# Two routed expert mixtures around a chunked gated linear-attention block

A Trainium2 kernel in Tile, and a series of changes to it. Each change is traced through the code, then its result is given.

The kernel sends four sequences of 512 tokens through a top-1 mixture of eight experts, a gated recurrent attention block, and the same mixture again; a flag that counts capacity overflow selects a dense fallback. `route` ranks tokens per expert, `scatter` writes normalised rows to DRAM by index, the `experts_*` functions run the two layers, and `combine` gathers rows back into `xs[b]` in place. `block` walks 16 pairs (four sequences by four head pairs), with chunk states in `cst`, decay rows in `pst`, and calls to `hook` that interleave mixture work. Long-lived data sit in two `stretch` tiles carved up by `held`, temporaries in tagged slots of `wk`, and matmul outputs in eight PSUM banks under four tags. Order comes from the dependencies of the traced accesses, plus explicit ones for the indexed DRAM rows.

## The inputs

The reference program's inputs, by name, type and shape:

~~~text
L0_attn_x: float32 [4, 512, 128]
L0_attn_ln_g: float32 [128]
L0_attn_ln_b: float32 [128]
L0_attn_mh_g: float32 [8, 64]
L0_attn_mh_b: float32 [8, 64]
L0_attn_W_up_l: float32 [256, 128]
L0_attn_b_up_l: float32 [256]
L0_attn_W_up_r: float32 [512, 128]
L0_attn_b_up_r: float32 [512]
L0_attn_W_down: float32 [128, 512]
L0_attn_b_down: float32 [128]
L0_attn_conv_w: float32 [4]
L0_attn_conv_b: float32 []
L0_attn_W_skip: float32 [512, 256]
L0_attn_b_skip: float32 [512]
L0_attn_W_i: float32 [8, 256]
L0_attn_b_i: float32 [8]
L0_attn_W_f: float32 [8, 256]
L0_attn_b_f: float32 [8]
L0_attn_W_o: float32 [512, 256]
L0_attn_b_o: float32 [512]
L0_attn_W_q: float32 [512, 256]
L0_attn_b_q: float32 [512]
L0_attn_W_k: float32 [512, 256]
L0_attn_b_k: float32 [512]
L0_attn_W_v: float32 [512, 256]
L0_attn_b_v: float32 [512]
L0_ffn_w_router: float32 [128, 8]
L0_ffn_w1: float32 [8, 128, 512]
L0_ffn_b1: float32 [8, 512]
L0_ffn_w2: float32 [8, 512, 128]
L0_ffn_b2: float32 [8, 128]
~~~

## The kernel

This version passes the check below.

~~~python
from contextlib import ExitStack
import concourse.bass as bass
import concourse.tile as tile
from concourse import mybir
from concourse._compat import with_exitstack
F32 = mybir.dt.float32
F32R = mybir.dt.float32r
BF16 = mybir.dt.bfloat16
I32 = mybir.dt.int32
AF = mybir.ActivationFunctionType
ALU = mybir.AluOpType
AX = mybir.AxisListType
B, S, D = 4, 512, 128
P = 128
NT = S // P
E, F = 8, 512
NF = F // P
H, HD = 8, 64
HID = H * HD
NC = HID // P
UP = 2 * D
NU = UP // P
K = 4
CAP = 15.0
EPS_LN, EPS_IN = 1e-5, 1e-6
MAGIC = 0x5F3759DF
C_B1, C_B2, C_BUPL, C_BSH = 0, 32, 40, 42
C_BUPR, C_BQ, C_BK, C_BSKIP, C_MHG, C_MHB = 50, 54, 58, 62, 66, 70
C_LNG, C_LNB, C_N = 74, 75, 76
R_BV, R_BO, R_BD, R_CW, R_CB, R_N = 0, 512, 1024, 1152, 1156, 1157
W_Q, W_K, W_SKIP, W_V, W_O, W_N = 0, 512, 1024, 1536, 2048, 2560
K_ID, K_U, K_REV, K_TOK = 0, P, 2 * P, 2 * P + E
K_WR, K_COL = 2 * P + E + 16, 2 * P + 2 * E + 16
A_C, A_R, A_V, A_O, A_N = 0, 256, 768, 1280, 1792
X_Q, X_K, X_SKIP, X_G, X_N = 0, 512, 1024, 1536, 1576
GF = 32
G_ROW, G_LEN, G_BIG = 64, 3, 256.0
BANKS = {"mm": 2, "at": 2, "nm": 2, "fm": 2}
BUFS = {
    "wa": 4, "w12": 2, "hT": 10, "yea": 2, "stg": 6, "xl": 4, "xe": 2, "xTa": 2, "yg": 4,
    "hf": 4, "hh": 5, "hl": 5, "w": 4, "k": 2, "q": 2, "qt": 2, "u": 2, "kt": 2, "r": 2,
    "xn": 2, "xc": 2, "dh": 4, "an": 2, "kw": 2, "dn": 2, "st": 2, "hsm": 2, "hv": 2, "hy": 2,
    "ha": 2, "hna": 2, "hnb": 2, "rst": 2, "rmv": 2, "rna": 2, "rnb": 2,
}
GROUPS = {"a": (4, 128), "b": (12, 320)}
@with_exitstack
def kernel_body(ctx, tc, t, out):
    nc = tc.nc
    V, A, G, PE = nc.vector, nc.scalar, nc.gpsimd, nc.tensor
    const = ctx.enter_context(tc.tile_pool(name="const", bufs=1))
    wk = ctx.enter_context(tc.tile_pool(name="wk", bufs=1))
    ps = ctx.enter_context(tc.tile_pool(name="ps", bufs=1, space=bass.MemoryType.PSUM))
    count = [0]
    def nm(s):
        count[0] += 1
        return f"{s}_{count[0]}"
    def psum(shape, tag):
        return ps.tile(shape, F32, tag=tag, name=nm("p" + tag), bufs=BANKS[tag])
    def sb(shape, tag, dtype=F32):
        return wk.tile(shape, dtype, tag=tag, name=nm(tag), bufs=BUFS.get(tag, 1))
    sizes = {
        F32: B * NT * D + K_COL + C_N + P + P + 8 + 4 * (3 * NT + NT * E // 2) + NC * D + R_N + 2 + 2 * NT * 2 * (HD + 1) + 2 + 4 * NC,
        F32R: 2 * A_N + 2 * NU * X_N + H * P + NC * P + S,
    }
    stretch = {d: const.tile([P, n], d, name=f"held{k}") for k, (d, n) in enumerate(sizes.items())}
    used = dict.fromkeys(sizes, 0)
    def held(shape, name, dtype=F32):
        n = 1
        for k in shape[1:]:
            n *= k
        c = used[dtype]
        used[dtype] += n
        assert used[dtype] <= sizes[dtype]
        d = stretch[dtype][0 : shape[0], c : c + n]
        if len(shape) == 3:
            d = d.rearrange("p (a b) -> p a b", a=shape[1])
        return d
    def load(name, shape, src):
        d = held(shape, name)
        nc.sync.dma_start(out=d, in_=src)
        return d
    def f32(ap):
        return ap.bitcast(F32)
    xs = [held([P, NT, D], f"x{b}") for b in range(B)]
    def load_x(b):
        nc.sync.dma_start(out=xs[b], in_=t["x"][b].rearrange("(i p) d -> p i d", p=P))
    load_x(0)
    kst = held([P, K_COL + C_N], "kst")
    nc.sync.dma_start(out=kst, in_=t["kst"])
    ident = kst[:, K_ID : K_ID + P]
    wr = kst[:, K_WR : K_WR + E]
    col = kst[:, K_COL : K_COL + C_N]
    rev = kst[:, K_REV : K_REV + E]
    tok = {"a": kst[:, K_TOK : K_TOK + 4], "b": kst[:, K_TOK + 4 : K_TOK + 16]}
    zero = sb([P, 512], "zero")
    G.memset(zero, 0.0)
    ones = held([P, P], "ones")
    G.memset(ones, 1.0)
    ustr = held([P, P // 2], "ustr").bitcast(BF16)
    V.tensor_copy(ustr, kst[:, K_U : K_U + P])
    onesb = held([P, P // 2], "onesb").bitcast(BF16)
    V.tensor_copy(onesb, ones)
    over = held([P, 8], "over")
    n_over = [0]
    scr, ysc = {}, {}
    for g, (n, C) in GROUPS.items():
        scr[g] = tc.dram_tile([E * C + n * P, D], F32, name=f"scr_{g}")
        ysc[g] = tc.dram_tile([E * C, D], F32, name=f"ysc_{g}")
    before = {g: [] for g in GROUPS}
    def raw(ins):
        return getattr(ins, "ins", ins)
    def after(ins, other):
        tc.add_manual_dep(
            ins, other.name,
            mybir.DependencyInfo(mybir.DependencyClass.Sync, mybir.DependencyReason.DATA),
            reason="rows of a mixture",
        )
    def clear(g):
        for r in range(0, E * GROUPS[g][1], 512):
            ins = nc.sync.dma_start(
                out=scr[g][r : r + 512].rearrange("(p q) d -> p (q d)", p=P), in_=zero
            )
            before[g].append(raw(ins))
    def gather(R, tile, rows, n):
        ins = raw(nc.sync.dma_start(
            out=tile, in_=scr[R["g"]][rows : rows + n * P].rearrange("(e p) d -> p e d", p=P)
        ))
        if not R["read"]:
            before[R["g"]] = []
        R["read"].append(ins)
        before[R["g"]].append(ins)
        for other in R["mine"]:
            after(ins, other)
        return ins
    clear("a")
    def rsqrt(y, v, shape, tag):
        a, b = sb(shape, tag + "na"), sb(shape, tag + "nb")
        V.tensor_scalar(y.bitcast(I32), v.bitcast(I32), 1, None, ALU.logical_shift_right)
        V.tensor_scalar(y.bitcast(I32), y.bitcast(I32), -1, MAGIC, ALU.mult, ALU.add)
        for _ in range(3):
            V.tensor_tensor(a, y, y, ALU.mult)
            V.scalar_tensor_tensor(b, a, -0.5, v, ALU.mult, ALU.mult)
            V.scalar_tensor_tensor(y, b, 1.5, y, ALU.add, ALU.mult)
    def product(p, terms):
        n = len(terms) * 3
        k = 0
        for lh, ll, rh, rl in terms:
            for l, r in ((lh, rh), (lh, rl), (ll, rh)):
                PE.matmul(p, l, r, start=(k == 0), stop=(k == n - 1))
                k += 1
    def split(h, l, w, eng=None):
        A.copy(h, w)
        (eng or G).tensor_tensor(l, w, f32(h), ALU.subtract)
    def choose(lg, n, wgt, oh):
        wide = [P, n, E]
        lgs, eq = sb(wide, "clg"), sb(wide, "ceq")
        mx, sm = sb([P, n, 1], "cmx"), sb([P, n, 1], "csm")
        fi = sb([P, n, 1], "cfi")
        V.tensor_copy(lgs, lg)
        V.tensor_reduce(mx, lgs, AX.X, ALU.max)
        V.tensor_tensor(eq, lgs, mx.to_broadcast(wide), ALU.is_equal)
        V.tensor_tensor(eq, eq, rev.unsqueeze(1).to_broadcast(wide), ALU.mult)
        V.tensor_reduce(fi, eq, AX.X, ALU.max)
        V.tensor_tensor(oh, eq, fi.to_broadcast(wide), ALU.is_equal)
        V.tensor_tensor(lgs, lgs, mx.to_broadcast(wide), ALU.subtract)
        A.activation(lgs, lgs, AF.Exp)
        V.tensor_reduce(sm, lgs, AX.X, ALU.add)
        V.tensor_scalar(sm, sm, 2.0, None, ALU.mult)
        V.reciprocal(wgt, sm)
        return fi
    chosen = {
        g: held([P, n * E // 2], f"oh{g}").bitcast(BF16).rearrange("p (n e) -> p n e", e=E)
        for g, (n, _) in GROUPS.items()
    }
    spots = {
        f"{g}{k}": [held([P, NT], f"{x}{g}{k}") for x in ("si", "gi", "wgt")]
        for g, (n, _) in GROUPS.items() for k in range(n // NT)
    }
    def group(g):
        return {"g": g, "mine": [], "read": [], "seqs": []}
    def route(b, R, tag="fm"):
        g, k = R["g"], len(R["seqs"])
        C = GROUPS[g][1]
        n, id_ = NT, f"{g}{k}"
        st, mv = sb([P, n, 6], "rst"), sb([P, n, 2], "rmv")
        xl = sb([P, n, D], "xl")
        x = xs[b]
        for j in range(n):
            V.bn_stats(st[:, j, :], x[:, j, :])
            V.bn_aggr(mv[:, j, :], st[:, j, :])
        va, rs = sb([P, n], "rva"), sb([P, n], "rrs")
        V.tensor_scalar(va, mv[:, :, 1], EPS_LN, None, ALU.add)
        rsqrt(rs, va, [P, n], "r")
        for j in range(n):
            V.tensor_scalar(
                xl[:, j, :], x[:, j, :], mv[:, j, 0:1], rs[:, j : j + 1],
                ALU.subtract, ALU.mult,
            )
        yield
        tp = psum([P, n, P], tag)
        for j in range(n):
            PE.transpose(tp[:, j, :], xl[:, j, :], ident)
        xT = sb([P, n, P], "rxT")
        A.copy(xT, tp)
        lg = psum([P, n, E], tag)
        for j in range(n):
            PE.matmul(lg[:, j, :], xT[:, j, :], wr, start=True, stop=True)
        oh = chosen[g]
        now = oh[:, k * n : (k + 1) * n, :]
        si, gi, wgt = spots[id_]
        si, gi, wgt = si.bitcast(I32), gi.bitcast(I32), wgt.unsqueeze(2)
        fi = choose(lg, n, wgt, now)
        yield
        wide = [P, n, E]
        t8, rk = sb(wide, "rt8"), sb([P, n, 1], "rrk")
        rp = psum(wide, tag)
        PE.matmul(rp, ustr, now, start=True, stop=False, skip_group_check=True)
        for j in range((k + 1) * n - 1):
            i = max(0, j + 1 - k * n)
            PE.matmul(
                rp[:, i:, :], onesb, oh[:, j : j + 1, :].to_broadcast([P, n - i, E]),
                start=False, stop=(i == n - 1), skip_group_check=True,
            )
        V.tensor_tensor(t8, rp, now, ALU.mult)
        V.tensor_reduce(rk, t8, AX.X, ALU.add)
        ec, pg = sb([P, n, 1], "rec"), sb([P, 1], "rpg")
        d, pos = sb([P, n, 1], "rd"), sb([P, n, 1], "rpos")
        V.tensor_scalar(ec, fi, -float(C), float(E * C), ALU.mult, ALU.add)
        V.tensor_tensor(pos, ec, rk, ALU.add)
        V.tensor_tensor(d, tok[g][:, k * n : (k + 1) * n].unsqueeze(2), pos, ALU.subtract)
        V.scalar_tensor_tensor(d, rk, float(C), d, ALU.is_ge, ALU.mult)
        V.tensor_tensor(si.unsqueeze(2), pos, d, ALU.add)
        V.scalar_tensor_tensor(gi.unsqueeze(2), rk, float(C - 1), ec, ALU.min, ALU.add)
        o = n_over[0]
        n_over[0] += 1
        V.tensor_reduce(pg, rk.rearrange("p n o -> p (n o)"), AX.X, ALU.max)
        V.tensor_scalar(over[:, o : o + 1], pg, float(C), None, ALU.is_ge)
        R["seqs"].append((b, si, gi, wgt, xl))
    def scatter(R, k, js=range(NT)):
        _, si, _, _, xl = R["seqs"][k]
        for j in js:
            ins = G.indirect_dma_start(
                out=scr[R["g"]],
                out_offset=bass.IndirectOffsetOnAxis(ap=si[:, j : j + 1], axis=0),
                in_=xl[:, j, :], in_offset=None,
            )
            ins = raw(ins)
            for other in R["mine"]:
                tc.declare_no_dep(ins, other, reason="distinct rows")
            for other in before[R["g"]]:
                after(ins, other)
            R["mine"].append(ins)
    def w_of(e, tile):
        nc.sync.dma_start(out=tile, in_=t["w12"][e])
        return tile[:, 0:F], tile[:, F:].rearrange("p (c d) -> p c d", d=D)
    def bias1(e, c):
        return col[:, C_B1 + e * NF + c : C_B1 + e * NF + c + 1]
    def fetch_a(then=None):
        ws = []
        for e in range(E):
            if e == E // 2 and then is not None:
                then()
            ws.append(w_of(e, sb([P, 2 * F], "wa")))
        return ws
    def experts_a(R, tags, ws, then=None):
        g, C = "a", GROUPS["a"][1]
        turn = [0]
        def bank(shape):
            turn[0] += 1
            return psum(shape, tags[turn[0] % len(tags)])
        b2 = sb([P, E, D], "b2")
        xes = []
        for e0 in range(0, E, 4):
            xe = sb([P, 4, D], "xe")
            xes.append(xe)
            ins = gather(R, xe, e0 * C, 4)
        with tc.issue_after(ins):
            nc.sync.dma_start(out=b2, in_=t["b2"].partition_broadcast(P))
            if then is not None:
                then()
        for e0 in range(0, E, 4):
            xe = xes[e0 // 4]
            tp = bank([P, 4, P])
            for k in range(4):
                PE.transpose(tp[:, k, :], xe[:, k, :], ident)
            xT = sb([P, 4, P], "xTa")
            A.copy(xT, tp)
            ye = sb([P, 4, D], "yea")
            yp = bank([P, 4, D])
            for k in range(4):
                e = e0 + k
                w1e, w2e = ws[e]
                hT = [sb([P, C], "hT") for c in range(NF)]
                hp = bank([P, NF, C])
                for c in range(NF):
                    PE.matmul(
                        hp[:, c, :], w1e[:, c * P : (c + 1) * P], xT[:, k, :],
                        start=True, stop=True,
                    )
                for c in range(NF):
                    if c < 2:
                        A.activation(hT[c], hp[:, c, :], AF.Relu, bias=bias1(e, c))
                    else:
                        V.tensor_scalar(hT[c], hp[:, c, :], bias1(e, c), 0.0, ALU.add, ALU.max)
                for c in range(NF):
                    PE.matmul(
                        yp[:, k, :], hT[c], w2e[:, c, :], start=(c == 0), stop=(c == NF - 1)
                    )
            V.tensor_tensor(ye, yp, b2[:, e0 : e0 + 4, :], ALU.add)
            nc.scalar.dma_start(
                out=ysc[g][e0 * C : (e0 + 4) * C].rearrange("(e p) d -> p e d", p=P), in_=ye
            )
    def experts_b(R):
        g, C = "b", GROUPS["b"][1]
        n = 2 * C // P
        parts = ((0, 3), (3, n))
        xT, yT, hs = {}, {}, {}
        def enter(q):
            xe = sb([P, n, D], "xe")
            gather(R, xe, 2 * q * C, n)
            xh, xl = sb([P, 2 * C], "xTh", F32R), sb([P, 2 * C], "xTl", F32R)
            for s0, s1 in parts:
                tp = psum([P, s1 - s0, P], "fm")
                for s in range(s0, s1):
                    PE.transpose(tp[:, s - s0, :], xe[:, s, :], ident)
                f = slice(s0 * P, s1 * P)
                tpf = tp.rearrange("p s t -> p (s t)")
                A.copy(xh[:, f], tpf)
                V.tensor_tensor(xl[:, f], tpf, f32(xh[:, f]), ALU.subtract)
            xT[q] = xh, xl
            yT[q] = sb([P, 2 * C], "yT")
        def first(e):
            q, k = divmod(e, 2)
            f = slice(k * C, (k + 1) * C)
            xh, xl = xT[q]
            w = sb([P, 2 * F], "w12")
            nc.sync.dma_start(out=w, in_=t["w12"][e])
            w1h, w1l = sb([P, F], "w1h", F32R), sb([P, F], "w1l", F32R)
            w2h, w2l = sb([P, F], "w2h", F32R), sb([P, F], "w2l", F32R)
            split(w1h, w1l, w[:, 0:F])
            split(w2h, w2l, w[:, F:], V)
            hs[e] = []
            for c in range(NF):
                cc = slice(c * P, (c + 1) * P)
                hp = psum([P, C], "fm")
                product(hp, [(w1h[:, cc], w1l[:, cc], xh[:, f], xl[:, f])])
                hf = sb([P, C], "hf")
                A.activation(hf, hp, AF.Relu, bias=bias1(e, c))
                hh, hl = sb([P, C], "hh", F32R), sb([P, C], "hl", F32R)
                V.tensor_copy(hh, hf)
                (V, G)[c % 2].tensor_tensor(hl, hf, f32(hh), ALU.subtract)
                hs[e].append((w2h[:, cc], w2l[:, cc], hh, hl))
        def second(e):
            q, k = divmod(e, 2)
            yp = psum([P, C], "fm")
            product(yp, hs[e])
            A.activation(
                yT[q][:, k * C : (k + 1) * C], yp, AF.Identity,
                bias=col[:, C_B2 + e : C_B2 + e + 1],
            )
        def leave(q):
            rows = slice(2 * q * C, 2 * (q + 1) * C)
            ye = sb([P, n, D], "ye")
            for s0, s1 in parts:
                tp = psum([P, s1 - s0, P], "fm")
                for s in range(s0, s1):
                    PE.transpose(tp[:, s - s0, :], yT[q][:, s * P : (s + 1) * P], ident)
                V.tensor_copy(ye[:, s0:s1, :], tp)
            nc.sync.dma_start(out=ysc[g][rows].rearrange("(s p) d -> p s d", p=P), in_=ye)
        enter(0)
        first(0)
        for e in range(E):
            if e + 1 < E:
                if (e + 1) % 2 == 0:
                    enter((e + 1) // 2)
                first(e + 1)
            second(e)
            if e % 2 == 1:
                leave(e // 2)
    def combine(R, k, js=range(NT), store=False):
        b, _, gi, wgt, _ = R["seqs"][k]
        for j in js:
            x = xs[b][:, j, :]
            yg = sb([P, D], "yg")
            G.indirect_dma_start(
                out=yg, out_offset=None, in_=ysc[R["g"]],
                in_offset=bass.IndirectOffsetOnAxis(ap=gi[:, j : j + 1], axis=0),
            )
            V.scalar_tensor_tensor(x, yg, wgt[:, j, :], x, ALU.mult, ALU.add)
            if store:
                nc.sync.dma_start(out=out[b, j * P : (j + 1) * P], in_=x)
    wah, wal = held([P, A_N], "wah", F32R), held([P, A_N], "wal", F32R)
    wxh, wxl = held([P, NU, X_N], "wxh", F32R), held([P, NU, X_N], "wxl", F32R)
    wd = held([P, NC, D], "wd")
    row = held([P, R_N], "row")
    selc, psel = held([P, H, P], "selc", F32R), held([P, NC, P], "psel", F32R)
    pst = held([P, S], "pst", F32R)
    bgate = held([H, 2], "bgate")
    cst = [held([P, NT, 2 * (HD + 1)], f"cst{k}") for k in range(2)]
    hb = held([P, 2 + NC], "hb")
    bk8 = held([P, NC], "bk8")
    bsk = held([P, NC], "bsk")
    mg8 = held([P, NC], "mg8")
    staged = {}
    def load_weights():
        nc.sync.dma_start(out=row, in_=t["rows"].partition_broadcast(P))
        def fetch(name, src, n=512):
            staged[name] = sb([P, n], "stg")
            nc.sync.dma_start(out=staged[name], in_=src)
        staged["up"] = sb([P, K - 1 + 2 * UP], "up")
        nc.sync.dma_start(out=staged["up"], in_=t["w_up"])
        fetch("right", t["w_up_r"])
        for w0 in (W_V, W_O):
            for u in range(NU):
                fetch((w0, u), t["w_proj"][u, :, w0 : w0 + HID])
        fetch("gate", t["w_gate"], NU * (X_N - X_G))
        nc.sync.dma_start(out=bgate, in_=t["gbias"])
        for q in range(4):
            fetch(q, t["sels"][:, q * 512 : (q + 1) * 512])
        for w0 in (W_K, W_Q, W_SKIP):
            for u in range(NU):
                fetch((w0, u), t["w_proj"][u, :, w0 : w0 + HID])
        nc.sync.dma_start(out=wd, in_=t["w_down"].rearrange("p (c d) -> p c d", d=D))
    def derive_weights():
        V.tensor_scalar(bgate, bgate, 1.0 / CAP, None, ALU.mult)
        for k in range(2):
            G.memset(cst[k], 0.0)
            G.memset(cst[k][0:HD, 0, HD : HD + 1], 1.0)
            G.memset(cst[k][HD:P, 0, 2 * HD + 1 : 2 * HD + 2], 1.0)
        lng, lnb = col[:, C_LNG : C_LNG + 1], col[:, C_LNB : C_LNB + 1]
        wul = staged["up"][:, 0 : K - 1 + UP]
        nat = staged["up"][:, K - 1 + UP :].rearrange("p (u d) -> p u d", d=D)
        wc = sb([P, UP], "wc")
        bsh = col[:, C_BSH : C_BSH + NU * K].rearrange("p (u k) -> p u k", k=K)
        bc = sb([P, NU], "bc")
        for m in range(K):
            tap = row[:, R_CW + m : R_CW + m + 1]
            if m == 0:
                V.tensor_scalar(wc, wul[:, 0:UP], tap, None, ALU.mult)
                V.tensor_scalar(
                    bc, bsh[:, :, 0], tap, row[:, R_CB : R_CB + 1], ALU.mult, ALU.add
                )
            else:
                V.scalar_tensor_tensor(wc, wul[:, m : m + UP], tap, wc, ALU.mult, ALU.add)
                V.scalar_tensor_tensor(bc, bsh[:, :, m], tap, bc, ALU.mult, ALU.add)
        wur = staged["right"]
        bp = psum([P, NU + NC + NU, 1], "mm")
        for u in range(NU):
            PE.matmul(bp[:, u, :], wc[:, u * P : (u + 1) * P], lnb, start=True, stop=True)
        for c in range(NC):
            PE.matmul(
                bp[:, NU + c, :], wur[:, c * P : (c + 1) * P], lnb, start=True, stop=True
            )
        for u in range(NU):
            PE.matmul(
                bp[:, NU + NC + u, :], wul[:, K - 1 + u * P : K - 1 + (u + 1) * P], lnb,
                start=True, stop=True,
            )
        bl = sb([P, NU], "bl")
        V.tensor_tensor(hb[:, 0:NU], bp[:, 0:NU, 0], bc, ALU.add)
        V.tensor_tensor(
            hb[:, NU:], bp[:, NU : NU + NC, 0], col[:, C_BUPR : C_BUPR + NC], ALU.add
        )
        V.tensor_tensor(bl, bp[:, NU + NC :, 0], col[:, C_BUPL : C_BUPL + NU], ALU.add)
        V.tensor_scalar(bk8, col[:, C_BK : C_BK + NC], HD ** -0.5, None, ALU.mult)
        V.tensor_scalar(mg8, col[:, C_MHG : C_MHG + NC], HD ** 0.5, None, ALU.mult)
        V.tensor_tensor(
            bsk, col[:, C_BSKIP : C_BSKIP + NC], col[:, C_MHB : C_MHB + NC], ALU.add
        )
        V.tensor_scalar(wc, wc, lng, None, ALU.mult)
        split(wah[:, A_C : A_C + UP], wal[:, A_C : A_C + UP], wc)
        V.tensor_scalar(wur, wur, lng, None, ALU.mult)
        split(wah[:, A_R : A_R + HID], wal[:, A_R : A_R + HID], wur, V)
        bb = sb([P, NU, P], "bb")
        for u in range(NU):
            V.tensor_scalar(bb[:, u, :], ones, bl[:, u : u + 1], None, ALU.mult)
        for a0, w0, r0 in ((A_V, W_V, R_BV), (A_O, W_O, R_BO)):
            ws = [staged[w0, u] for u in range(NU)]
            pp, pb = psum([P, HID], "mm"), psum([P, HID], "mm")
            for u in range(NU):
                PE.matmul(pp, nat[:, u, :], ws[u], start=(u == 0), stop=(u == NU - 1))
            for u in range(NU):
                PE.matmul(pb, bb[:, u, :], ws[u], start=(u == 0), stop=(u == NU - 1))
            V.tensor_tensor(row[:, r0 : r0 + HID], pb, row[:, r0 : r0 + HID], ALU.add)
            w = sb([P, HID], "wf")
            A.activation(w, pp, AF.Copy, scale=lng)
            split(wah[:, a0 : a0 + HID], wal[:, a0 : a0 + HID], w)
        split(
            wxh[:, :, X_G:X_N], wxl[:, :, X_G:X_N],
            staged["gate"].rearrange("p (u c) -> p u c", u=NU),
        )
        for q, dst in enumerate((selc[:, 0:4, :], selc[:, 4:8, :], psel, pst)):
            V.tensor_copy(dst if q == 3 else dst.rearrange("p h t -> p (h t)"), staged[q])
        for x0, w0 in ((X_K, W_K), (X_Q, W_Q), (X_SKIP, W_SKIP)):
            for u in range(NU):
                w = staged[w0, u]
                if w0 == W_K:
                    V.tensor_scalar(w, w, HD ** -0.5, None, ALU.mult)
                split(
                    wxh[:, u, x0 : x0 + HID], wxl[:, u, x0 : x0 + HID], w, (G, V)[u]
                )
    seqs = [dict() for _ in range(B)]
    pairs = [dict() for _ in range(B * NC)]
    def norm(s):
        q, x = seqs[s], xs[s]
        st, mv = sb([P, NT, 6], "lst"), sb([P, NT, 2], "lmv")
        for i in range(NT):
            V.bn_stats(st[:, i, :], x[:, i, :])
            V.bn_aggr(mv[:, i, :], st[:, i, :])
        va, rs = sb([P, 2, NT], "lva"), sb([P, 2, NT], "lrs")
        V.tensor_scalar(va[:, 0, :], mv[:, :, 1], EPS_LN, None, ALU.add)
        V.tensor_scalar(
            va[:, 1, :], mv[:, :, 1], 1.0 + EPS_IN, EPS_LN * EPS_IN, ALU.mult, ALU.add
        )
        rsqrt(rs, va, [P, 2, NT], "l")
        xn = sb([P, NT, D], "xn")
        for i in range(NT):
            V.tensor_scalar(
                xn[:, i, :], x[:, i, :], mv[:, i, 0:1], rs[:, 1, i : i + 1],
                ALU.subtract, ALU.mult,
            )
        sc, bi = sb([P, NT, 1], "lsc"), sb([P, NT, 1], "lbi")
        V.scalar_tensor_tensor(
            bi, mv[:, :, 0:1], -1.0, rs[:, 0, :].unsqueeze(2), ALU.mult, ALU.mult
        )
        V.tensor_scalar(sc, rs[:, 0, :].unsqueeze(2), 1.0, None, ALU.add)
        for i in range(NT):
            A.activation(
                x[:, i, :], x[:, i, :], AF.Identity, bias=bi[:, i, :], scale=sc[:, i, :]
            )
        G.tensor_tensor(
            x, x, row[:, R_BD : R_BD + D].unsqueeze(1).to_broadcast([P, NT, D]), ALU.add
        )
        tp = psum([P, NT, P], "mm")
        for i in range(NT):
            PE.transpose(tp[:, i, :], xn[:, i, :], ident)
        q["nh"], q["nl"] = sb([P, S], "xnh", F32R), sb([P, S], "xnl", F32R)
        tpf = tp.rearrange("p i t -> p (i t)")
        A.copy(q["nh"], tpf)
        V.tensor_tensor(q["nl"], tpf, f32(q["nh"]), ALU.subtract)
    def conv(s):
        q = seqs[s]
        q["ch"], q["cl"] = sb([P, NU, S], "xch", F32R), sb([P, NU, S], "xcl", F32R)
        for u in range(NU):
            p = psum([P, S], "mm")
            w = slice(A_C + u * P, A_C + (u + 1) * P)
            product(p, [(wah[:, w], wal[:, w], q["nh"], q["nl"])])
            xc = sb([P, S], "xc")
            A.activation(xc, p, AF.Silu, bias=hb[:, u : u + 1])
            V.tensor_copy(q["ch"][:, u, :], xc)
            V.tensor_tensor(q["cl"][:, u, :], xc, f32(q["ch"][:, u, :]), ALU.subtract)
    def from_conv(p, q, c0, n):
        product(
            p,
            [
                (wxh[:, u, c0 : c0 + n], wxl[:, u, c0 : c0 + n], q["ch"][:, u, :], q["cl"][:, u, :])
                for u in range(NU)
            ],
        )
    def gates(s):
        q = seqs[s]
        p = psum([GF + H, S], "mm")
        from_conv(p, q, X_G, X_N - X_G)
        gi, gf, gs = sb([H, S], "gi"), sb([H, S], "gf"), sb([H, S], "gs")
        R = sb([H, NT, 1], "gR")
        A.activation(gi, p[0:H, :], AF.Tanh, bias=bgate[:, 0:1], scale=1.0 / CAP)
        A.activation(gf, p[GF : GF + H, :], AF.Tanh, bias=bgate[:, 1:2], scale=1.0 / CAP)
        V.tensor_tensor_scan(
            gs, ones[0:H, 0:1].to_broadcast([H, S]), gf, 0.0, ALU.mult, ALU.add
        )
        V.tensor_tensor(gi, gi, gs, ALU.subtract)
        V.tensor_tensor_scan(gf, gi, gi, 0.0, ALU.max, ALU.max)
        G.memset(R[:, 0, :], 0.0)
        V.tensor_copy(
            R[:, 1:NT, :], gf.rearrange("h (i t) -> h i t", t=P)[:, 0 : NT - 1, P - 1 : P]
        )
        gi3, gf3 = (g.rearrange("h (i t) -> h i t", t=P) for g in (gi, gf))
        gs3 = gs.rearrange("h (i t) -> h i t", t=P)
        V.tensor_tensor(gs3, R.to_broadcast([H, NT, P]), gf3, ALU.subtract)
        g2 = gf3[:, 0:3, :]
        V.tensor_tensor(
            g2, gi3[:, 0:3, :], R[:, 1:NT, :].to_broadcast([H, 3, P]), ALU.subtract
        )
        V.tensor_tensor(gi3, gi3, R.to_broadcast([H, NT, P]), ALU.subtract)
        m = pst
        V.tensor_copy(m[0:H, :], gs)
        V.tensor_tensor(m[GF : GF + H, :], gs, f32(m[0:H, :]), ALU.subtract)
        gt = psum([P, 7, H], "at")
        for i in range(NT):
            PE.transpose(gt[:, i, :], gi3[:, i, :], ident[0:H, 0:H])
        for i in range(3):
            PE.transpose(gt[:, NT + i, :], g2[:, i, :], ident[0:H, 0:H])
        q["an"], q["kw"] = sb([P, NT, H], "an"), sb([P, 3, H], "kw")
        A.activation(q["an"], gt[:, 0:NT, :], AF.Copy, scale=CAP)
        A.activation(q["kw"], gt[:, NT:, :], AF.Exp, scale=CAP)
    def values(s):
        q = seqs[s]
        q["va"] = sb([P, NT, H, HD + 1], "va")
        G.memset(q["va"][:, :, :, HD : HD + 1], 1.0)
        for i in range(NT):
            p = psum([P, HID], ("nm", "mm")[i % 2])
            r = slice(i * P, (i + 1) * P)
            w = slice(A_V, A_V + HID)
            product(p, [(q["nh"][:, r], q["nl"][:, r], wah[:, w], wal[:, w])])
            V.tensor_tensor(
                q["va"][:, i, :, 0:HD],
                p.rearrange("p (h d) -> p h d", d=HD),
                row[:, R_BV : R_BV + HID].rearrange("p (h d) -> p h d", d=HD),
                ALU.add,
            )
    def outgate(s):
        q = seqs[s]
        q["th"] = sb([P, NT, HID], "th")
        for i in range(NT):
            p = psum([P, HID], ("at", "mm")[i % 2])
            r = slice(i * P, (i + 1) * P)
            w = slice(A_O, A_O + HID)
            product(p, [(q["nh"][:, r], q["nl"][:, r], wah[:, w], wal[:, w])])
            V.tensor_tensor(q["th"][:, i, :], p, row[:, R_BO : R_BO + HID], ALU.add)
            A.activation(q["th"][:, i, :], q["th"][:, i, :], AF.Tanh, scale=0.5)
    turn = [0]
    def bank(j):
        turn[0] += 1
        return "fm" if 4 <= j < 11 and turn[0] % 2 else "at"
    def keys(j):
        s, c = divmod(j, NC)
        q, h = seqs[s], pairs[j]
        p = psum([P, S], "mm")
        from_conv(p, q, X_K + c * P, P)
        h["k"] = sb([P, S], "k")
        A.activation(h["k"], p, AF.Identity, bias=bk8[:, c : c + 1])
    def queries(j):
        s, c = divmod(j, NC)
        q, h = seqs[s], pairs[j]
        p = psum([P, S], "mm")
        from_conv(p, q, X_Q + c * P, P)
        h["q"] = sb([P, S], "q")
        A.activation(h["q"], p, AF.Identity, bias=col[:, C_BQ + c : C_BQ + c + 1])
    def decays(j):
        s, c = divmod(j, NC)
        q, h = seqs[s], pairs[j]
        h["w"] = []
        for k in range(2):
            p = psum([P, NT, P], bank(j))
            PE.matmul(
                p.rearrange("p i t -> p (i t)"), selc[:, 2 * c + k, :], pst, start=True, stop=True
            )
            w = sb([P, NT, P], "w")
            for i in range(NT):
                A.activation(
                    w[:, i, :], p[:, i, :], AF.Exp,
                    bias=q["an"][:, i, 2 * c + k : 2 * c + k + 1], scale=CAP,
                )
            G.affine_select(
                out=w, in_=w, pattern=[[0, NT], [1, P]], compare_op=ALU.is_ge,
                fill=0.0, base=0, channel_multiplier=-1,
            )
            h["w"].append(w)
    def carried(j):
        s, c = divmod(j, NC)
        q, h = seqs[s], pairs[j]
        p = psum([P, S], bank(j))
        PE.matmul(p, psel[:, c, :], pst, start=True, stop=True)
        h["E"] = sb([P, S], "E")
        A.activation(h["E"], p, AF.Exp, scale=CAP)
        h["qt"] = sb([P, S], "qt")
        G.tensor_tensor(h["qt"], h["q"], h["E"], ALU.mult)
        p = psum([P, 3, 2, HD], "mm")
        for i in range(3):
            PE.transpose(
                p[:, i].rearrange("p k d -> p (k d)"), h["k"][:, i * P : (i + 1) * P], ident
            )
        h["kt"] = sb([P, 3, 2, HD], "kt")
        V.tensor_tensor(
            h["kt"], p,
            q["kw"][:, :, 2 * c : 2 * c + 2].unsqueeze(3).to_broadcast([P, 3, 2, HD]),
            ALU.mult,
        )
    def states(j):
        s, c = divmod(j, NC)
        q, h = seqs[s], pairs[j]
        C = h["C"] = cst[j % 2]
        p = psum([P, 3, HD + 1], bank(j))
        for i in range(3):
            for k in range(2):
                PE.matmul(
                    p[k * HD : (k + 1) * HD, i, :], h["kt"][:, i, k, :],
                    q["va"][:, i, 2 * c + k, :], start=True, stop=True,
                )
        for i in range(3):
            for k in range(2):
                r, f = slice(k * HD, (k + 1) * HD), slice(k * (HD + 1), (k + 1) * (HD + 1))
                V.scalar_tensor_tensor(
                    C[r, i + 1, f], C[r, i, f], h["E"][r, (i + 1) * P - 1 : (i + 1) * P],
                    p[r, i, :], ALU.mult, ALU.add,
                )
    def scores(j):
        s, c = divmod(j, NC)
        h = pairs[j]
        for k in range(2):
            r = slice(k * HD, (k + 1) * HD)
            p = psum([P, NT, P], bank(j))
            for i in range(NT):
                f = slice(i * P, (i + 1) * P)
                PE.matmul(p[:, i, :], h["k"][r, f], h["q"][r, f], start=True, stop=True)
            V.tensor_tensor(h["w"][k], h["w"][k], p, ALU.mult)
    def mix(j):
        s, c = divmod(j, NC)
        q, h = seqs[s], pairs[j]
        u = h["u"] = sb([P, NT, 2, HD], "u")
        dn = sb([P, NT, 2], "dn")
        st = sb([P, NT, 2, 6], "st")
        for g in range(2):
            p = psum([P, 2, 2, HD + 1], "nm")
            for il in range(2):
                i = 2 * g + il
                PE.matmul(
                    p[:, il].rearrange("p k d -> p (k d)"), h["qt"][:, i * P : (i + 1) * P],
                    h["C"][:, i, :], start=(il == 0), stop=False, skip_group_check=True,
                )
                for k in range(2):
                    PE.matmul(
                        p[:, il, k, :], h["w"][k][:, i, :], q["va"][:, i, 2 * c + k, :],
                        start=False, stop=(il == 1 and k == 1), skip_group_check=True,
                    )
            V.tensor_scalar(
                dn[:, 2 * g : 2 * g + 2, :], p[:, :, :, HD], 1.0, (4.0 * EPS_IN * HD) ** 0.5,
                ALU.max, ALU.mult,
            )
            for il in range(2):
                i = 2 * g + il
                V.scalar_tensor_tensor(
                    u[:, i], q["th"][:, i, c * P : (c + 1) * P].rearrange("p (k d) -> p k d", d=HD),
                    1.0, p[:, il, :, 0:HD], ALU.add, ALU.mult,
                )
            for il in range(2):
                for k in range(2):
                    V.bn_stats(st[:, 2 * g + il, k, :], u[:, 2 * g + il, k, :])
        shape = [P, NT, 2]
        sm, v, y = sb(shape, "hsm"), sb(shape, "hv"), sb(shape, "hy")
        a, tt = sb(shape, "ha"), G.tensor_tensor
        tt(sm, st[:, :, :, 1], st[:, :, :, 4], ALU.add)
        tt(a, st[:, :, :, 1], st[:, :, :, 4], ALU.subtract)
        G.tensor_scalar(a, a, (HD / 4.0) ** 0.5, None, ALU.mult)
        tt(v, st[:, :, :, 2], st[:, :, :, 5], ALU.add)
        tt(a, a, a, ALU.mult)
        tt(dn, dn, dn, ALU.mult)
        tt(v, v, a, ALU.add)
        tt(v, v, dn, ALU.add)
        rsqrt(y, v, shape, "h")
        u8 = u.rearrange("p i k d -> p (i k) d")
        wide = [P, 2 * NT, HD]
        V.scalar_tensor_tensor(
            u8, sm.rearrange("p i k -> p (i k)").unsqueeze(2).to_broadcast(wide), -0.5, u8,
            ALU.mult, ALU.add,
        )
        tt(u8, u8, y.rearrange("p i k -> p (i k)").unsqueeze(2).to_broadcast(wide), ALU.mult)
    def rights(s):
        q = seqs[s]
        q["r"] = sb([P, NC, S], "r")
        for c in range(NC):
            p = psum([P, S], "mm")
            w = slice(A_R + c * P, A_R + (c + 1) * P)
            product(p, [(wah[:, w], wal[:, w], q["nh"], q["nl"])])
            A.activation(q["r"][:, c, :], p, AF.Silu, bias=hb[:, NU + c : NU + c + 1])
    def skips(j):
        s, c = divmod(j, NC)
        q, h = seqs[s], pairs[j]
        p = psum([P, S], "mm")
        from_conv(p, q, X_SKIP + c * P, P)
        h["sk"] = sb([P, S], "sk")
        A.activation(h["sk"], p, AF.Identity, bias=bsk[:, c : c + 1])
    def gated(j):
        s, c = divmod(j, NC)
        q, h = seqs[s], pairs[j]
        p = psum([P, NT, P], "mm")
        for i in range(NT):
            PE.transpose(p[:, i, :], h["u"][:, i].rearrange("p k d -> p (k d)"), ident)
        z = q["r"][:, c, :]
        V.scalar_tensor_tensor(
            h["sk"], p.rearrange("p i t -> p (i t)"), mg8[:, c : c + 1],
            h["sk"], ALU.mult, ALU.add,
        )
        G.tensor_tensor(z, h["sk"], z, ALU.mult)
    def down(s):
        q = seqs[s]
        p = psum([P, NT, D], "mm")
        for i in range(NT):
            for c in range(NC):
                PE.matmul(
                    p[:, i, :], q["r"][:, c, i * P : (i + 1) * P], wd[:, c, :],
                    start=(c == 0), stop=(c == NC - 1),
                )
        V.tensor_tensor(xs[s], p, xs[s], ALU.add)
    def block(hook=None):
        hook = hook or (lambda *at: None)
        norm(0)
        conv(0)
        hook(-1, "end")
        rights(0)
        values(0)
        outgate(0)
        gates(0)
        keys(0)
        queries(0)
        decays(0)
        carried(0)
        states(0)
        N = B * NC
        for j in range(N):
            s, c = divmod(j, NC)
            last = c == NC - 1
            scores(j)
            if not last:
                decays(j + 1)
            if c > 0:
                skips(j - 1)
            if not last:
                keys(j + 1)
            if c > 0:
                gated(j - 1)
            if not last:
                queries(j + 1)
            hook(j, "mid")
            mix(j)
            if last:
                skips(j)
                if s + 1 < B:
                    if s == 0:
                        hook(j, "norm")
                        norm(s + 1)
                    conv(s + 1)
                    rights(s + 1)
                    values(s + 1)
                    outgate(s + 1)
                    gates(s + 1)
                    keys(j + 1)
                    queries(j + 1)
                gated(j)
                down(s)
                hook(j, "down")
            if j + 1 < N:
                if last:
                    decays(j + 1)
                carried(j + 1)
                states(j + 1)
            hook(j, "end")
            if c == 1 and 0 < s < B - 1:
                norm(s + 1)
    def dense(b):
        st, mv = sb([P, NT, 6], "lst"), sb([P, NT, 2], "lmv")
        x, xl = xs[b], sb([P, NT, D], "xl")
        for i in range(NT):
            V.bn_stats(st[:, i, :], x[:, i, :])
            V.bn_aggr(mv[:, i, :], st[:, i, :])
        va, rs = sb([P, NT], "vaa"), sb([P, NT], "rsa")
        V.tensor_scalar(va, mv[:, :, 1], EPS_LN, None, ALU.add)
        rsqrt(rs, va, [P, NT], "ra")
        for i in range(NT):
            V.tensor_scalar(
                xl[:, i, :], x[:, i, :], mv[:, i, 0:1], rs[:, i : i + 1],
                ALU.subtract, ALU.mult,
            )
        tp = psum([P, NT, P], "mm")
        for i in range(NT):
            PE.transpose(tp[:, i, :], xl[:, i, :], ident)
        xT = sb([P, NT, P], "xT")
        A.copy(xT, tp)
        lg = psum([P, NT, E], "at")
        for i in range(NT):
            PE.matmul(lg[:, i, :], xT[:, i, :], wr, start=True, stop=True)
        oh = sb([P, NT, E], "ohd")
        wgt = sb([P, NT, 1], "dw")
        choose(lg, NT, wgt, oh)
        for e in range(E):
            w1e, w2e = w_of(e, sb([P, 2 * F], "w12"))
            b2 = sb([P, D], "yg")
            nc.sync.dma_start(out=b2, in_=t["b2"][e : e + 1].partition_broadcast(P))
            m = sb([P, NT, 1], "rrk")
            V.tensor_tensor(m, oh[:, :, e : e + 1], wgt, ALU.mult)
            yp = psum([P, NT, D], "nm")
            hT = [sb([P, S], "dh") for _ in range(NF)]
            for c in range(NF):
                hp = psum([P, S], "at")
                PE.matmul(
                    hp, w1e[:, c * P : (c + 1) * P], xT.rearrange("p i t -> p (i t)"),
                    start=True, stop=True,
                )
                A.activation(hT[c], hp, AF.Relu, bias=bias1(e, c))
            for i in range(NT):
                for c in range(NF):
                    PE.matmul(
                        yp[:, i, :], hT[c][:, i * P : (i + 1) * P], w2e[:, c, :],
                        start=(c == 0), stop=(c == NF - 1),
                    )
            ye = sb([P, NT, D], "dy")
            V.tensor_tensor(ye, yp, b2.unsqueeze(1).to_broadcast([P, NT, D]), ALU.add)
            for i in range(NT):
                V.scalar_tensor_tensor(
                    x[:, i, :], ye[:, i, :], m[:, i, :], x[:, i, :], ALU.mult, ALU.add
                )
    def run(steps):
        for _ in steps:
            pass
    ra, rb = group("a"), group("b")
    ws = fetch_a(lambda: [load_x(b) for b in range(1, B)])
    run(route(0, ra))
    scatter(ra, 0)
    for b in range(1, B):
        run(route(b, rb, "mm"))
    experts_a(ra, ("fm", "at", "nm"), ws, lambda: (clear("b"), load_weights()))
    for b in range(1, B):
        scatter(rb, b - 1)
    combine(ra, 0)
    derive_weights()
    r2, step = [], []
    def hook(j, at):
        s, c = divmod(j, NC)
        if at == "norm":
            combine(rb, 0)
        elif at == "down" and s < 3:
            if s == 0:
                r2.append(group("b"))
            step.append(route(s, r2[0], "mm" if s < 2 else "fm"))
            next(step[-1])
            if s == 2:
                run(step.pop())
        elif at == "mid" and c == 0 and step:
            next(step[-1])
        elif j < 0:
            experts_b(rb)
        elif at == "end":
            if c == 0 and step:
                run(step.pop())
            if s == 1:
                combine(rb, 1 + c // 2, (2 * (c % 2), 2 * (c % 2) + 1))
            if s == 3:
                if c < 2:
                    scatter(r2[0], 2, (2 * c, 2 * c + 1))
            elif s > 0:
                scatter(r2[0], s - 1, (c,))
    block(hook)
    ra = group("a")
    run(route(3, ra, "mm"))
    scatter(ra, 0)
    experts_b(r2[0])
    for k in range(3):
        combine(r2[0], k, store=True)
    experts_a(ra, ("at", "nm", "mm"), fetch_a())
    combine(ra, 0, store=True)
    ov = sb([P, 1], "ov")
    V.tensor_reduce(ov, over, AX.X, ALU.add)
    fp = psum([1, 1], "mm")
    PE.matmul(fp, ov, ones[:, 0:1], start=True, stop=True)
    flag = sb([1, 1], "flag", I32)
    V.tensor_copy(flag, fp)
    full = nc.values_load(flag[0:1, 0:1], min_val=0, max_val=4 * P)
    with tc.If(full != 0):
        for b in range(B):
            load_x(b)
            dense(b)
        block()
        for b in range(B):
            dense(b)
            nc.sync.dma_start(out=out[b].rearrange("(i p) d -> p i d", p=P), in_=xs[b])
def _layout(a):
    import numpy as np
    def f(name):
        return np.asarray(a["L0_attn_" + name])
    def chunks(v):
        return v.reshape(-1, P).T
    bl = np.concatenate([np.zeros(K - 1, np.float32), f("b_up_l")])
    shifted = np.stack([bl[m : m + UP] for m in range(K)], 1).reshape(NU, P, K)
    cols = np.concatenate(
        [
            chunks(np.asarray(a["L0_ffn_b1"])),
            chunks(np.asarray(a["L0_ffn_b2"])),
            chunks(f("b_up_l")),
            shifted.transpose(1, 0, 2).reshape(P, NU * K),
            chunks(f("b_up_r")),
            chunks(f("b_q")),
            chunks(f("b_k")),
            chunks(f("b_skip")),
            chunks(f("mh_g")),
            chunks(f("mh_b")),
            chunks(f("ln_g")),
            chunks(f("ln_b")),
        ],
        1,
    )
    rows = np.concatenate(
        [f("b_v"), f("b_o"), f("b_down"), f("conv_w"), f("conv_b").reshape(1)]
    )
    def by_chunk(v):
        return v.reshape(-1, P, v.shape[1]).transpose(1, 0, 2).reshape(P, -1)
    gate = np.zeros((UP, X_N - X_G), np.float32)
    gate[:, 0:H], gate[:, GF : GF + H] = f("W_i").T, f("W_f").T
    p = np.arange(P)
    sel = np.zeros((P, H, P), np.float32)
    psel = np.zeros((P, NC, P), np.float32)
    pst = np.zeros((P, S), np.float32)
    for h in range(H):
        for r in (h, GF + h):
            sel[r, h, :] = 1.0
            psel[r, h // 2, (h % 2) * HD : (h % 2 + 1) * HD] = 1.0
    for r in range(-(-P // G_LEN)):
        sel[G_ROW + r, :, :] = np.where(p // G_LEN > r, -G_BIG, 0.0)
        pst[G_ROW + r] = np.tile(p // G_LEN == r, NT)
    tok = [
        E * c + np.arange(n)[None, :] * P + p[:, None] for n, c in GROUPS.values()
    ]
    kst = np.concatenate(
        [
            np.eye(P), p[:, None] < p[None, :], np.tile(E - np.arange(E), (P, 1)), *tok,
            np.asarray(a["L0_ffn_w_router"]), cols,
        ],
        1,
        dtype=np.float32,
    )
    return {
        "x": f("x"),
        "rows": rows,
        "gbias": np.stack([f("b_i"), f("b_f")], 1),
        "b2": np.asarray(a["L0_ffn_b2"]),
        "w12": np.concatenate(
            [
                np.asarray(a["L0_ffn_w1"]),
                np.asarray(a["L0_ffn_w2"]).reshape(E, NF, P, D).transpose(0, 2, 1, 3).reshape(E, P, F),
            ],
            2,
        ),
        "w_up": np.concatenate(
            [np.zeros((P, K - 1), np.float32), f("W_up_l").T, by_chunk(f("W_up_l"))], 1
        ),
        "w_up_r": f("W_up_r").T,
        "w_proj": np.concatenate(
            [f(n).T for n in ("W_q", "W_k", "W_skip", "W_v", "W_o")], 1
        ).reshape(NU, P, W_N),
        "w_gate": by_chunk(gate),
        "w_down": by_chunk(f("W_down").T),
        "sels": np.concatenate([sel.reshape(P, H * P), psel.reshape(P, NC * P), pst], 1),
        "kst": kst,
    }
def kernel(**inputs):
    import numpy as _np
    import concourse.bacc as _bacc
    import concourse.tile as _tile
    from concourse import mybir as _mybir
    from concourse.bass_utils import run_bass_kernel_spmd as _run
    nc = _bacc.Bacc("TRN2", target_bir_lowering=False, num_devices=1)
    arrays, args = {}, {}
    for name, a in _layout(inputs).items():
        a = _np.ascontiguousarray(a)
        arrays[f"in_{name}_dram"] = a
        args[name] = nc.dram_tensor(
            f"in_{name}_dram", a.shape, _mybir.dt.from_np(a.dtype), kind="ExternalInput"
        ).ap()
    out = nc.dram_tensor(
        "out_0_dram", (B, S, D), _mybir.dt.from_np(_np.dtype("float32")), kind="ExternalOutput"
    ).ap()
    with _tile.TileContext(nc, auto_bufs=True, schedule_with_timeline_sim=True) as tc:
        kernel_body(tc, args, out)
    r = _run(nc, [arrays], core_ids=[0])
    return r.results[0]["out_0_dram"]
~~~

## The check

Each version is built for the chip and then run in the instruction-level simulator with its race detector on. The run must end, and the outputs must be finite and agree with the reference within bounds. A version can fail by a data race (a PSUM bank conflict among them), a semaphore race, a deadlock, NaN or inf, wrong values, a read of memory that it has not written, or a refusal by the build. The simulator fills memory that was never written with NaN and refuses most reads of bytes that still belong to an earlier tile. Tile gives a tile its slot at its first write; tiles of one tag take their slots in the order in which the code first writes them, while other ready work may be reordered; a deadlock over slots is found when the kernel is built.

## Change 1, to the kernel above

~~~diff
--- before.py
+++ after.py
@@ -40,7 +40,7 @@
     "wa": 4, "w12": 2, "hT": 10, "yea": 2, "stg": 6, "xl": 4, "xe": 2, "xTa": 2, "yg": 4,
     "hf": 4, "hh": 5, "hl": 5, "w": 4, "k": 2, "q": 2, "qt": 2, "u": 2, "kt": 2, "r": 2,
     "xn": 2, "xc": 2, "dh": 4, "an": 2, "kw": 2, "dn": 2, "st": 2, "hsm": 2, "hv": 2, "hy": 2,
-    "ha": 2, "hna": 2, "hnb": 2, "rst": 2, "rmv": 2, "rna": 2, "rnb": 2,
+    "ha": 2, "hna": 2, "hnb": 2, "va": 2, "th": 2, "xch": 2, "xcl": 2, "xnh": 2, "xnl": 2, "rst": 2, "rmv": 2, "rna": 2, "rnb": 2,
 }
 GROUPS = {"a": (4, 128), "b": (12, 320)}
 @with_exitstack
@@ -796,11 +796,11 @@
         hook = hook or (lambda *at: None)
         norm(0)
         conv(0)
-        hook(-1, "end")
+        gates(0)
+        hook(-1, "start")
         rights(0)
         values(0)
         outgate(0)
-        gates(0)
         keys(0)
         queries(0)
         decays(0)
@@ -809,44 +809,50 @@
         N = B * NC
         for j in range(N):
             s, c = divmod(j, NC)
-            last = c == NC - 1
+            more = s + 1 < B
             scores(j)
-            if not last:
+            if j + 1 < N:
+                if c == 3:
+                    hook(j, "norm")
+                    if s == 0:
+                        norm(1)
+                        conv(1)
+                        gates(1)
                 decays(j + 1)
-            if c > 0:
+            if j > 0:
                 skips(j - 1)
-            if not last:
+            if j + 1 < N:
                 keys(j + 1)
-            if c > 0:
+            if j > 0:
                 gated(j - 1)
-            if not last:
+            if j + 1 < N:
                 queries(j + 1)
+            if j > 0 and c == 0:
+                down(s - 1)
+                hook(j, "down")
             hook(j, "mid")
             mix(j)
-            if last:
-                skips(j)
-                if s + 1 < B:
-                    if s == 0:
-                        hook(j, "norm")
-                        norm(s + 1)
+            if c == 3 and more:
+                if s == 0:
+                    rights(1)
+                    values(1)
+                    outgate(1)
+            if j + 1 < N:
+                carried(j + 1)
+                states(j + 1)
+            if more and s > 0:
+                if c == 1:
+                    norm(s + 1)
                     conv(s + 1)
+                elif c == 2:
+                    gates(s + 1)
                     rights(s + 1)
                     values(s + 1)
                     outgate(s + 1)
-                    gates(s + 1)
-                    keys(j + 1)
-                    queries(j + 1)
-                gated(j)
-                down(s)
-                hook(j, "down")
-            if j + 1 < N:
-                if last:
-                    decays(j + 1)
-                carried(j + 1)
-                states(j + 1)
             hook(j, "end")
-            if c == 1 and 0 < s < B - 1:
-                norm(s + 1)
+        skips(N - 1)
+        gated(N - 1)
+        down(B - 1)
     def dense(b):
         st, mv = sb([P, NT, 6], "lst"), sb([P, NT, 2], "lmv")
         x, xl = xs[b], sb([P, NT, D], "xl")
@@ -916,29 +922,28 @@
     r2, step = [], []
     def hook(j, at):
         s, c = divmod(j, NC)
-        if at == "norm":
+        if at == "start":
+            experts_b(rb)
+        elif at == "norm" and s == 0:
             combine(rb, 0)
-        elif at == "down" and s < 3:
-            if s == 0:
+        elif at == "down":
+            if s == 1:
                 r2.append(group("b"))
-            step.append(route(s, r2[0], "mm" if s < 2 else "fm"))
+            step.append(route(s - 1, r2[0], "mm" if s < 3 else "fm"))
             next(step[-1])
-            if s == 2:
+            if s == 3:
                 run(step.pop())
-        elif at == "mid" and c == 0 and step:
+        elif at == "mid" and c == 1 and step:
             next(step[-1])
-        elif j < 0:
-            experts_b(rb)
         elif at == "end":
-            if c == 0 and step:
+            if c == 1 and step:
                 run(step.pop())
             if s == 1:
                 combine(rb, 1 + c // 2, (2 * (c % 2), 2 * (c % 2) + 1))
-            if s == 3:
-                if c < 2:
-                    scatter(r2[0], 2, (2 * c, 2 * c + 1))
-            elif s > 0:
-                scatter(r2[0], s - 1, (c,))
+            if s == 3 and c < 2:
+                scatter(r2[0], 2, (2 * c, 2 * c + 1))
+            elif 0 < s < 3 and c > 1:
+                scatter(r2[0], s - 1, (2 * c - 4, 2 * c - 3))
     block(hook)
     ra = group("a")
     run(route(3, ra, "mm"))
~~~

The change gives six tags a second slot and re-pipelines `block` across sequence boundaries, moving `norm`, `conv`, `gates`, `down` and the `hook` calls to new points. Two things are to be checked: whether every row of `xs[s + 1]` has received its `combine` before `norm(s + 1)` reads it, and whether `pst` keeps sequence `s`'s values until the last `decays` and `carried` of that sequence have read them.

In `hook`, the `at == "end"` branch runs `combine(rb, 1 + c // 2, (2 * (c % 2), 2 * (c % 2) + 1))` when `s == 1`. `rb` holds sequences 1, 2, 3 at indices 0, 1, 2, so sequence 2 receives row tiles 0 and 1 at pair 4 and tiles 2 and 3 at pair 5. In pair 5, `if c == 1:` calls `norm(s + 1)`, which is `norm(2)`, and `hook(j, "end")` stands below it. Dependencies follow the traced order, so `norm(2)` reads and rewrites tiles 2 and 3 of `xs[2]` before the expert rows are added. Sequence 1 is combined by `hook(j, "norm")` above `norm(1)`, and sequence 3 at pairs 6 and 7, before `norm(3)` at pair 9.

`gates(1)` writes `pst` at pair 3, after `decays(3)` and `carried(3)` were traced at pair 2. `gates(2)` and `gates(3)` stand at pairs 6 and 10, below `decays` and `carried` of pairs 7 and 11, so `pst` survives its readers.

Tokens 256 to 511 of sequence 2 are therefore normalised without the first mixture's output, and their results are wrong.

Verdict: it gives wrong values.

Result: the version gave wrong values.

~~~text
output 0 (4, 512, 128): relative error 1.129e-01 (under 2e-2 is asked for); farthest at (2, 475, 95): -3.5878946781158447 for 0.44310104846954346
~~~

## Change 2, to the kernel above

~~~diff
--- before.py
+++ after.py
@@ -59,7 +59,7 @@
     def sb(shape, tag, dtype=F32):
         return wk.tile(shape, dtype, tag=tag, name=nm(tag), bufs=BUFS.get(tag, 1))
     sizes = {
-        F32: B * NT * D + K_COL + C_N + P + P + 8 + 4 * (3 * NT + NT * E // 2) + NC * D + R_N + 2 + 2 * NT * 2 * (HD + 1) + 2 + 4 * NC,
+        F32: B * NT * D + K_COL + C_N + P + P + 8 + 4 * (3 * NT + NT * E // 2) + NC * D + R_N + 2 + 2 * NT * (HD + 1) + 2 + 4 * NC,
         F32R: 2 * A_N + 2 * NU * X_N + H * P + NC * P + S,
     }
     stretch = {d: const.tile([P, n], d, name=f"held{k}") for k, (d, n) in enumerate(sizes.items())}
@@ -396,7 +396,7 @@
     selc, psel = held([P, H, P], "selc", F32R), held([P, NC, P], "psel", F32R)
     pst = held([P, S], "pst", F32R)
     bgate = held([H, 2], "bgate")
-    cst = [held([P, NT, 2 * (HD + 1)], f"cst{k}") for k in range(2)]
+    cst = [held([P, NT, HD + 1], f"cst{k}") for k in range(2)]
     hb = held([P, 2 + NC], "hb")
     bk8 = held([P, NC], "bk8")
     bsk = held([P, NC], "bsk")
@@ -425,8 +425,7 @@
         V.tensor_scalar(bgate, bgate, 1.0 / CAP, None, ALU.mult)
         for k in range(2):
             G.memset(cst[k], 0.0)
-            G.memset(cst[k][0:HD, 0, HD : HD + 1], 1.0)
-            G.memset(cst[k][HD:P, 0, 2 * HD + 1 : 2 * HD + 2], 1.0)
+            G.memset(cst[k][:, 0, HD : HD + 1], 1.0)
         lng, lnb = col[:, C_LNG : C_LNG + 1], col[:, C_LNB : C_LNB + 1]
         wul = staged["up"][:, 0 : K - 1 + UP]
         nat = staged["up"][:, K - 1 + UP :].rearrange("p (u d) -> p u d", d=D)
@@ -688,54 +687,51 @@
                     q["va"][:, i, 2 * c + k, :], start=True, stop=True,
                 )
         for i in range(3):
+            V.scalar_tensor_tensor(
+                C[:, i + 1, :], C[:, i, :], h["E"][:, (i + 1) * P - 1 : (i + 1) * P], p[:, i, :],
+                ALU.mult, ALU.add,
+            )
+    def scores(j):
+        h = pairs[j]
+        ps_ = [psum([P, NT, P], bank(j)) for _ in range(2)]
+        for i in range(NT):
+            f = slice(i * P, (i + 1) * P)
             for k in range(2):
-                r, f = slice(k * HD, (k + 1) * HD), slice(k * (HD + 1), (k + 1) * (HD + 1))
-                V.scalar_tensor_tensor(
-                    C[r, i + 1, f], C[r, i, f], h["E"][r, (i + 1) * P - 1 : (i + 1) * P],
-                    p[r, i, :], ALU.mult, ALU.add,
-                )
-    def scores(j):
-        s, c = divmod(j, NC)
-        h = pairs[j]
+                r = slice(k * HD, (k + 1) * HD)
+                PE.matmul(ps_[k][:, i, :], h["k"][r, f], h["q"][r, f], start=True, stop=True)
         for k in range(2):
-            r = slice(k * HD, (k + 1) * HD)
-            p = psum([P, NT, P], bank(j))
-            for i in range(NT):
-                f = slice(i * P, (i + 1) * P)
-                PE.matmul(p[:, i, :], h["k"][r, f], h["q"][r, f], start=True, stop=True)
-            V.tensor_tensor(h["w"][k], h["w"][k], p, ALU.mult)
+            V.tensor_tensor(h["w"][k], h["w"][k], ps_[k], ALU.mult)
     def mix(j):
         s, c = divmod(j, NC)
         q, h = seqs[s], pairs[j]
         u = h["u"] = sb([P, NT, 2, HD], "u")
         dn = sb([P, NT, 2], "dn")
         st = sb([P, NT, 2, 6], "st")
-        for g in range(2):
-            p = psum([P, 2, 2, HD + 1], "nm")
-            for il in range(2):
-                i = 2 * g + il
+        ps_ = [psum([P, NT, HD + 1], "nm") for _ in range(2)]
+        for i in range(NT):
+            for k in range(2):
+                r = slice(k * HD, (k + 1) * HD)
                 PE.matmul(
-                    p[:, il].rearrange("p k d -> p (k d)"), h["qt"][:, i * P : (i + 1) * P],
-                    h["C"][:, i, :], start=(il == 0), stop=False, skip_group_check=True,
+                    ps_[k][:, i, :], h["qt"][r, i * P : (i + 1) * P], h["C"][r, i, :],
+                    start=(i == 0), stop=False, skip_group_check=True,
                 )
-                for k in range(2):
-                    PE.matmul(
-                        p[:, il, k, :], h["w"][k][:, i, :], q["va"][:, i, 2 * c + k, :],
-                        start=False, stop=(il == 1 and k == 1), skip_group_check=True,
-                    )
+        for k in range(2):
+            p = ps_[k]
+            for i in range(NT):
+                PE.matmul(
+                    p[:, i, :], h["w"][k][:, i, :], q["va"][:, i, 2 * c + k, :],
+                    start=False, stop=(i == NT - 1), skip_group_check=True,
+                )
             V.tensor_scalar(
-                dn[:, 2 * g : 2 * g + 2, :], p[:, :, :, HD], 1.0, (4.0 * EPS_IN * HD) ** 0.5,
+                dn[:, :, k : k + 1], p[:, :, HD:], 1.0, (4.0 * EPS_IN * HD) ** 0.5,
                 ALU.max, ALU.mult,
             )
-            for il in range(2):
-                i = 2 * g + il
-                V.scalar_tensor_tensor(
-                    u[:, i], q["th"][:, i, c * P : (c + 1) * P].rearrange("p (k d) -> p k d", d=HD),
-                    1.0, p[:, il, :, 0:HD], ALU.add, ALU.mult,
-                )
-            for il in range(2):
-                for k in range(2):
-                    V.bn_stats(st[:, 2 * g + il, k, :], u[:, 2 * g + il, k, :])
+            f = slice(c * P + k * HD, c * P + (k + 1) * HD)
+            V.scalar_tensor_tensor(
+                u[:, :, k, :], q["th"][:, :, f], 1.0, p[:, :, 0:HD], ALU.add, ALU.mult
+            )
+            for i in range(NT):
+                V.bn_stats(st[:, i, k, :], u[:, i, k, :])
         shape = [P, NT, 2]
         sm, v, y = sb(shape, "hsm"), sb(shape, "hv"), sb(shape, "hy")
         a, tt = sb(shape, "ha"), G.tensor_tensor
~~~

The change packs both heads' states into a `cst` of half the width, makes `mix` accumulate per head from 64-partition operands, and interleaves the heads in `scores`. Two things are to be checked: whether each `nm` bank in `mix` has its written-bits cleared exactly once, before any of its partial sums, and whether the two PSUM tiles that `scores` holds at once can always get slots.

Each `ps_[k]` in `mix` is 4 × 65 fp32, 1040 bytes, so it occupies one bank, and tag `nm` has two. A bank receives eight matmuls: four from `h["qt"][r, i * P : (i + 1) * P]` and four from `h["w"][k][:, i, :]`. Only `start=(i == 0)` of the first four sets the flag. Every output covers 128 partitions, and by the Trainium skill's page "PSUM — Partial Sum Buffer" that first matmul clears its whole bank across all four quadrants and no other bank. Chunks 1 to 3 then find clear bits and overwrite; the later four find set bits and add. Same-bank accesses within one tile stay in traced order. Partitions `r` of `C` hold head `k`, which is what `states` wrote.

In `scores` the two `bank(j)` calls are consecutive. Pairs 4 to 10 get one `fm` and one `at`; the others get two `at`, which has two slots. The earlier tiles of both tags are released by readers traced before `scores(j)`, none of which needs a score tile of pair `j`. Both slots come free, and each multiply then releases its own.

Verdict: it passes the check.

Result: the version passed the check.

## Change 3, on top of change 2

~~~diff
--- before.py
+++ after.py
@@ -792,11 +792,11 @@
         hook = hook or (lambda *at: None)
         norm(0)
         conv(0)
-        hook(-1, "end")
+        gates(0)
+        hook(-1, "start")
         rights(0)
         values(0)
         outgate(0)
-        gates(0)
         keys(0)
         queries(0)
         decays(0)
~~~

The change moves `gates(0)` ahead of the first `hook` call in `block` and passes that call "start" instead of "end". Two things are to be checked: whether `hook(-1, "start")` reaches the branch that runs `experts_b(rb)`, and whether what `gates(0)` writes to `pst`, `q["an"]` and `q["kw"]` remains intact until `decays` and `carried` read it.

In `hook`, `divmod(-1, NC)` gives `s` = -1 and `c` = 3. With `at` equal to "start" the tests for "norm", "down" and "mid" all fail, and the next one is `elif j < 0:`, which runs `experts_b(rb)`. That test stands above `elif at == "end":`, so the branch is chosen by `j`, not by the new word. The fallback's `block()` uses `lambda *at: None`, which accepts any arguments.

`gates(0)` reads `q["ch"]` and `q["cl"]`, which `conv(0)` writes on the line above, and the weights and `bgate` finished by `derive_weights`. It rewrites rows 0 to 7 and 32 to 39 of `pst`. `experts_b` names neither `pst` nor tags `an` and `kw`, and its PSUM tiles are all `fm`, while `gates` uses `mm` and `at`. The next writer of `pst` is `gates(1)`, at pair 3 below `mix(3)`; `decays` and `carried` of pairs 0 to 3 are all traced earlier. Tags `an` and `kw` have two slots, so `gates(1)` takes the other one. Every reader of sequence 0 finds its own gate values.

Verdict: it passes the check.

Result: the version passed the check.
